# A change to a kernel

A Trainium2 kernel in raw Bass. Each change is traced through the code before it is run; then its result is given, and at the end why.

## The inputs

From the reference program:

~~~python
kernel_name = 'mk_perceiver_d2_seqx_r4_a83f61'
~~~

The reference program's inputs, by name, type and shape:

~~~text
x: float32 [16, 64, 256]
ctx_1024: float32 [16, 1601, 256]
mask_B_ik0: int32 [16]
mask_Bx1xSxS2_fk0: float32 [16, 1, 64, 1601]
L0_xattn_Wq: float32 [256, 256]
L0_xattn_Wk: float32 [256, 256]
L0_xattn_Wv: float32 [256, 256]
L0_xattn_Wo: float32 [256, 256]
L0_attn_time_decay: float32 [256]
L0_attn_time_first: float32 [256]
L0_attn_Wk_t: float32 [256, 256]
L0_attn_Wv_t: float32 [256, 256]
L0_attn_Wr_t: float32 [256, 256]
L0_attn_Wk_c: float32 [1024, 256]
L0_attn_Wv_c: float32 [256, 1024]
L0_attn_Wr_c: float32 [256, 256]
L0_attn_ln1_g: float32 [256]
L0_attn_ln1_b: float32 [256]
L0_attn_ln2_g: float32 [256]
L0_attn_ln2_b: float32 [256]
L0_attn_mix_k: float32 [256]
L0_attn_mix_v: float32 [256]
L0_attn_mix_r: float32 [256]
L0_attn_cmix_k: float32 [256]
L0_attn_cmix_r: float32 [256]
L0_ffn_Wr: float32 [256, 8]
L0_ffn_W1: float32 [8, 256, 1024]
L0_ffn_b1: float32 [8, 1024]
L0_ffn_W2: float32 [8, 1024, 256]
L0_ffn_b2: float32 [8, 256]
L1_xattn_Wq: float32 [256, 256]
L1_xattn_bq: float32 [256]
L1_xattn_Wk: float32 [256, 256]
L1_xattn_bk: float32 [256]
L1_xattn_Wv: float32 [256, 256]
L1_xattn_bv: float32 [256]
L1_xattn_Wo: float32 [256, 256]
L1_xattn_bo: float32 [256]
L1_attn_Wq: float32 [256, 256]
L1_attn_Wk: float32 [256, 128]
L1_attn_Wv: float32 [256, 128]
L1_attn_Wo: float32 [256, 256]
L1_attn_lambda_q1: float32 [8]
L1_attn_lambda_k1: float32 [8]
L1_attn_lambda_q2: float32 [8]
L1_attn_lambda_k2: float32 [8]
L1_attn_rms_w: float32 [16]
L1_ffn_w_router: float32 [256]
L1_ffn_w_block: float32 [256, 256]
~~~

## The kernel

This version passes the check below. Parts that the changes do not touch are left out, as marked.

~~~python
from contextlib import ExitStack
import numpy as np
import concourse.bass as bass
from concourse import mybir
F32 = mybir.dt.float32
F32R = mybir.dt.float32r
ACT = mybir.ActivationFunctionType
ALU = mybir.AluOpType
AX = mybir.AxisListType
P = 128
NB, T, D, KEYS = 16, 64, 256, 1601
TOK = NB * T
NT = TOK // P
HALVES = D // P
BANK = 512
# ... lines 16 to 24 left out
    parts = []
    def put(name, a):
        a = np.asarray(a, np.float32)
        full = np.zeros((P, a.shape[1]), np.float32)
        full[:a.shape[0]] = a
        CONST[name] = (sum(x.shape[1] for x in parts), a.shape[1])
        parts.append(full)
# ... lines 32 to 51 left out
    return np.concatenate(parts, axis=1)
CONSTANTS = shape_constants()
class Chip:
    def __init__(self, nc):
        self.nc, self.used = nc, []
    def sem(self, name):
        self.used.append(self.nc.alloc_semaphore(name))
        return self.used[-1]
# ... lines 60 to 62 left out
        self.used = []
def after(eng, sem, count):
    if not isinstance(count, int) or count > 0:
        eng.wait_ge(sem, count)
def counted(eng, sem):
    at = [0]
    def link(ins):
        at[0] += 1
        ins.then_inc(sem, 1)
        eng.wait_ge(sem, at[0])
    return link
def split_products(nc, out, stat, mov, start, stop):
    (sh, sl), (mh, ml) = stat, mov
    nc.tensor.matmul(out, sh, mh, start=start, stop=False)
    nc.tensor.matmul(out, sh, ml, start=False, stop=False)
    return nc.tensor.matmul(out, sl, mh, start=False, stop=stop)
# ... lines 79 to 81 left out
        block = ctx.enter_context(nc.Block())
        @block.sync
        def _(sp):
            sp.dma_start(chip.x[:, :, :], dram["x"].rearrange("n p c -> p n c")).then_inc(loaded, 16)
            sp.dma_start(chip.const[:, :], dram["constants"]).then_inc(loaded, 16)
            sp.wait_ge(loaded, 32)
def norm_stage(nc, chip, x, y, yT, weights, affine=None, twice=False, more_sync=None, more_pool=None, tag=""):
    with ExitStack() as ctx:
        def sb(name, shape, dt=F32):
            return ctx.enter_context(nc.sbuf_tensor(name + tag, shape, dt))
        def sem(name):
            return chip.sem(name + tag)
# ... lines 94 to 97 left out
        chain, var_ready, std_ready, y_ready = (
            sem("norm_" + n) for n in ("chain", "var_ready", "std_ready", "y_ready"))
        turned, loaded = sem("norm_turned"), sem("norm_loaded")
        block = ctx.enter_context(nc.Block())
        rounds = [(x, y), (y, z)] if twice else [(x, y)]
        @block.sync
        def _(sp):
            for tile, view in weights:
                sp.dma_start(tile, view).then_inc(loaded, 16)
            if more_sync is not None:
                more_sync(sp)
            if weights:
                sp.wait_ge(loaded, 16 * len(weights))
        if more_pool is not None:
            @block.gpsimd
            def _(pool):
                more_pool(pool, loaded)
# ... lines 115 to 158 left out
def chan(w):
    return w.rearrange("(c p) n -> p c n", p=P)
# ... lines 161 to 164 left out
        block = ctx.enter_context(nc.Block())
        @block.sync
        def _(sp):
            cross.load(sp, 0, 2)
            cross.load(sp, 0, 3)
# ... lines 170 to 178 left out
        def _(dve):
            for h in range(HALVES):
                for q in range(2):
                    dve.wait_ge(done, 2 * h + q + 1)
                    nc.vector.tensor_scalar(qT[:, h, BANK * q:BANK * q + BANK], ps[2 * h + q][:, :],
                                            bq[:, h:h + 1], scale, ALU.add, ALU.mult)
        @block.scalar
        def _(act):
            for s in cross.stack:
                for j in range(4):
                    nc.scalar.activation(s[96:P, j, :], chip.cst("one")[96:P, :].to_broadcast([PW, KPAD]), ACT.Copy)
        @block.gpsimd
        def _(pool):
            cross.split(pool, 0, 2)
            cross.split(pool, 0, 3)
class Cross:
    def __init__(self, nc, chip, ctx, ctxT, tag):
        def sb(name, shape, dt=F32):
            return ctx.enter_context(nc.sbuf_tensor(name + tag, shape, dt))
        self.nc, self.ctxT = nc, ctxT
# ... lines 199 to 213 left out
        w, cols = self.width(j), slice(BANK * j, BANK * j + self.width(j))
# ... lines 215 to 250 left out
    RING = 3
# ... lines 252 to 256 left out
        def sb(name, shape, dt=F32):
            return ctx.enter_context(nc.sbuf_tensor(name + tag, shape, dt))
        def sem(name):
            return chip.sem(name + tag)
# ... lines 261 to 266 left out
        parts = sb("max_parts", [P, 4, 4])
# ... lines 268 to 285 left out
        block = ctx.enter_context(nc.Block())
        def even(chunk):
            return cross.width(chunk) + (cross.width(chunk) & 1)
        def rows(tile):
            return min(P, KEYS - P * tile)
# ... lines 291 to 631 left out
        ones = ctx.enter_context(nc.sbuf_tensor("ones" + tag, [1, P], F32))
        block = ctx.enter_context(nc.Block())
# ... lines 634 to 655 left out
def rwkv_stage(nc, chip, dram, tag):
    F = 4 * D
    FC = F // P
    with ExitStack() as ctx:
        def sb(name, shape, dt=F32):
            return ctx.enter_context(nc.sbuf_tensor(name + tag, shape, dt))
        y, shifted = sb("y", [P, NT, D]), sb("shifted", [P, HALVES, NB, T + 1])
        cols = {n: sb(n, [P, HALVES]) for n in ("ln1_g", "ln1_b", "ln2_g", "ln2_b", "time_first")}
# ... lines 664 to 668 left out
            def _(dve):
                nc.vector.memset(shifted[:, :, :, 0:1], 0.0)
# ... lines 671 to 677 left out
        norm_stage(nc, chip, chip.x, y, target, weights, affine=(cols["ln1_g"], cols["ln1_b"]), twice=True, tag=tag)
# ... lines 679 to 684 left out
        now, before = shifted[:, h, :, 1:T + 1], shifted[:, h, :, 0:T]
# ... lines 686 to 688 left out
def time_mix(nc, chip, y, shifted, mixes, first, wt, tag):
    EPS = 1e-8
    with ExitStack() as ctx:
        def sb(name, shape, dt=F32):
            return ctx.enter_context(nc.sbuf_tensor(name + tag, shape, dt))
        def sem(name):
            return chip.sem(name + tag)
        rest = sb("rest", [P, 5, HALVES])
        mixed, part = [sb(f"mixed{i}", [P, HALVES, TOK]) for i in range(3)], sb("part", [P, NB, T])
# ... lines 698 to 703 left out
        chain, mixed_ready, projected, kept = sem("chain"), sem("mixed_ready"), sem("projected"), sem("kept")
# ... lines 705 to 708 left out
        block = ctx.enter_context(nc.Block())
# ... lines 710 to 712 left out
        def _(dve):
# ... lines 714 to 764 left out
            for q in range(NT // 2):
                dve.wait_ge(wkv_turned, q + 1)
                rows = y[:, 2 * q:2 * q + 2, :]
                nc.vector.tensor_tensor(rows, rows, ps[q][:, :].rearrange("p (a c) -> p a c", c=D), ALU.add)
        @block.tensor
        def _(pe):
            for i, n in enumerate(("Wk_t", "Wv_t", "Wr_t")):
                pe.wait_ge(mixed_ready, i + 1)
                for h in range(HALVES):
                    for q in range(2):
                        bank = 4 * (i % 2) + 2 * h + q
# ... lines 776 to 790 left out
        def _(act):
            for i in range(3):
                for h in range(HALVES):
                    for q in range(2):
                        act.wait_ge(projected, 4 * i + 2 * h + q + 1)
                        nc.scalar.activation(kvr[i][:, h, BANK * q:BANK * q + BANK],
                                             ps[4 * (i % 2) + 2 * h + q][:, :],
                                             ACT.Sigmoid if i == 2 else ACT.Copy).then_inc(kept, 1)
            for h in range(HALVES):
                for t, before, f, after in ((e, e_in, ACT.Exp, e_out), (gap, gap_in, ACT.Exp, gap_out),
# ... lines 801 to 804 left out
                    nc.scalar.activation(t[:, :], t[:, :], f).then_inc(after, 1)
def channel_mix(nc, chip, y, shifted, mixes, wrc, wkc, wvc, tag):
    FC = wvc.shape[1]
    with ExitStack() as ctx:
        def sb(name, shape, dt=F32):
            return ctx.enter_context(nc.sbuf_tensor(name + tag, shape, dt))
        def sem(name):
            return chip.sem(name + tag)
        rest, part = sb("crest", [P, 5, HALVES]), sb("cpart", [P, NB, T])
        mixed = [sb(f"cmixed{i}", [P, HALVES, TOK]) for i in range(2)]
        hidden, gate = sb("hidden", [P, FC, TOK]), sb("gate", [P, NT, D])
        pk = [ctx.enter_context(nc.psum_tensor(f"ck{i}{tag}", [P, BANK], F32)) for i in range(4)]
        pv = [ctx.enter_context(nc.psum_tensor(f"cv{i}{tag}", [P, BANK], F32)) for i in range(4)]
        chain, mixed_ready, up, relu, squared = (sem("cchain"), sem("cmixed_ready"), sem("up"), sem("relu"),
                                                 sem("squared"))
        gated, gate_ready, down = sem("gated"), sem("gate_ready"), sem("down")
        block = ctx.enter_context(nc.Block())
        @block.vector
        def _(dve):
# ... lines 824 to 830 left out
            for n in range(NT):
                dve.wait_ge(gate_ready, n // 2 + 1)
                dve.wait_ge(down, 2 * (n // 2) + 2)
# ... lines 834 to 837 left out
        def _(pe):
            pe.wait_ge(mixed_ready, 1)
            for q in range(2):
                for f in range(FC):
# ... lines 842 to 847 left out
                    ins.then_inc(up, 1)
# ... lines 849 to 855 left out
            for n in range(NT):
                if n % 4 == 0:
                    pe.wait_ge(squared, FC * (n // 4 + 1))
                pe.wait_ge(gate_ready, n // 2 + 1)
                for f in range(FC):
                    ins = nc.tensor.matmul(pv[n // 2][:, D * (n % 2):D * (n % 2) + D], hidden[:, f, P * n:P * n + P],
                                           wvc[:, f, :], start=f == 0, stop=f == FC - 1)
                ins.then_inc(down, 1)
        @block.scalar
        def _(act):
            for u in range(2 * FC):
                act.wait_ge(up, u + 1)
                q, f = u // FC, u % FC
                nc.scalar.activation(hidden[:, f, BANK * q:BANK * q + BANK], pk[u % 4][:, :], ACT.Relu).then_inc(relu, 1)
            for i in range(4):
                act.wait_ge(gated, i + 1)
                nc.scalar.activation(gate[:, 2 * i:2 * i + 2, :], pv[i][:, :].rearrange("p (a c) -> p a c", c=D),
                                     ACT.Sigmoid).then_inc(gate_ready, 1)
        @block.gpsimd
        def _(pool):
            for u in range(2 * FC):
# ... lines 877 to 1093 stand in the diff
    with ExitStack() as ctx:
        def sb(name, shape, dt=F32):
            return ctx.enter_context(nc.sbuf_tensor(name + tag, shape, dt))
        def sem(name):
            return chip.sem(name + tag)
        yT, wo = sb("yT", [P, HALVES, TOK]), sb("wo", [P, HALVES, D])
        wq, wk, wv = sb("wq", [P, HALVES, 2 * D]), sb("wk", [P, HALVES, D]), sb("wv", [P, HALVES, P])
        lam, gain = sb("lam", [P, 4, HD]), sb("gain", [P, 2 * HD])
        with nc.sbuf_tensor("y" + tag, [P, NT, D], F32) as y:
            def all_rows(a):
                return a.rearrange("(o d) -> o d", o=1).to_broadcast([P, a.shape[0]])
            weights = [(wq[:, :, :], chan(dram["dWq"])), (wk[:, :, :], chan(dram["dWk"])),
                       (wv[:, :, :], chan(dram["L1_attn_Wv"])), (wo[:, :, :], chan(dram["dWo"])),
                       (gain[:, :], all_rows(dram["L1_attn_rms_w"]))]
            weights += [(lam[:, i, :], all_rows(dram["L1_attn_lambda_" + n])) for i, n in
                        enumerate(("q1", "k1", "q2", "k2"))]
# ... lines 1110 to 1113 left out
        with ExitStack() as c2:
            twice = c2.enter_context(nc.sbuf_tensor("twice" + tag, [P, HALVES, NB, 2, T], F32))
# ... lines 1116 to 1119 left out
            chain, projected, rotated, v_done, lam_in, lam_out, doubled = [
# ... lines 1121 to 1124 left out
            def _(pool):
                for c in range(HALVES):
                    src = yT[:, c, :].rearrange("p (b t) -> p b t", t=T)
                    for a in range(2):
                        nc.gpsimd.tensor_copy(twice[:, c, :, a, :], src).then_inc(doubled, 1)
            @block.tensor
            def _(pe):
                for i in range(3):
                    for q in range(2):
                        for sw in range(2):
                            bank = (4 * i + 2 * q + sw) % 8
# ... lines 1136 to 1153 left out
            def _(dve):
# ... lines 1155 to 1157 left out
                nc.vector.tensor_reduce(ls[:, 0:2], lp[:, :, :], AX.X, ALU.add).then_inc(lam_in, 1)
                for i in range(3):
                    for q in range(2):
                        bank = (4 * i + 2 * q) % 8
# ... lines 1162 to 1179 left out
            def _(act):
                act.wait_ge(lam_in, 1)
                nc.scalar.activation(ls[:, 0:2], ls[:, 0:2], ACT.Exp).then_inc(lam_out, 1)
# ... lines 1183 to 1188 left out
        with ExitStack() as c3:
            sq = c3.enter_context(nc.sbuf_tensor("sq" + tag, [P, NB, P], F32))
            ms = c3.enter_context(nc.sbuf_tensor("ms" + tag, [P, ALL], F32))
            pt = [c3.enter_context(nc.psum_tensor(f"ht{i}{tag}", [P, BANK], F32)) for i in range(4)]
            chain, squared, mean_ready, root, normed, turned = [
# ... lines 1194 to 1208 left out
            def _(dve):
# ... lines 1210 to 1219 left out
                nc.vector.tensor_tensor(groups(heads), groups(heads), gain[:, :].rearrange(
                    "p (o d) -> p o d", o=1).to_broadcast([P, ALL, 2 * HD]), ALU.mult).then_inc(normed, 1)
            @block.tensor
            def _(pe):
                pe.wait_ge(normed, 1)
                for b in range(NB):
                    ins = nc.tensor.transpose(pt[b // 4][:, P * (b % 4):P * (b % 4) + P], heads[:, b, :], chip.ident)
                    if b % 4 == 3:
                        ins.then_inc(turned, 1)
        output_stage(nc, chip, qT, wo, None, None, 0, tag)
def causal_maps(nc, chip, qT, kT, v, heads, unit_weight, tag):
    U, KV, HD = 16, 8, 8
    with ExitStack() as ctx:
        def sb(name, shape, dt=F32):
            return ctx.enter_context(nc.sbuf_tensor(name + tag, shape, dt))
        def sem(name):
            return chip.sem(name + tag)
# ... lines 1237 to 1243 left out
        pt = [ctx.enter_context(nc.psum_tensor(f"dt{i}{tag}", [P, BANK], F32)) for i in range(2)]
        po = [ctx.enter_context(nc.psum_tensor(f"do{i}{tag}", [P, BANK], F32)) for i in range(2)]
        blocks_ready, scored, shifted, exp_done, waits_passed = (sem("blocks_ready"), sem("scored"), sem("shifted"),
# ... lines 1247 to 1249 left out
        block = ctx.enter_context(nc.Block())
        def wide(a):
            return a.rearrange("p (u o) -> p u o", o=1).to_broadcast([P, U, T])
        def bodies(eng, body):
            body(0, 0)
            body(1, 1)
            with eng.Fori(1, NB // 2) as i:
                body(2 * i, 0)
                body(2 * i + 1, 1)
# ... lines 1259 to 1262 left out
            def passed(sem_, count):
                pool.wait_ge(sem_, count)
                pool.sem_inc(waits_passed, 1)
# ... lines 1266 to 1303 left out
            def body(b, par):
                scores(b, par)
                if known(b, 1):
                    values(b - 1, 1 - par)
# ... lines 1308 to 1315 left out
            def body(b, par):
                act.wait_ge(shifted, b + 1)
                nc.scalar.activation(sc[par][:, :, :], sc[par][:, :, :], ACT.Exp).then_inc(exp_done, 1)
                if known(b, 1):
                    move(b - 1, 1 - par)
# ... lines 1321 to 1348 left out
            def body(b, par):
                take(b, par)
                if known(b, 2):
                    keep(b - 2, par)
                if known(b, 1):
                    weigh(b - 1, 1 - par)
# ... lines 1355 to 1358 left out
def depths_stage(nc, chip, dram, tag):
    KEPT = float(int(T * 0.75))
    with ExitStack() as ctx:
        def sb(name, shape, dt=F32):
            return ctx.enter_context(nc.sbuf_tensor(name + tag, shape, dt))
        def sem(name):
            return chip.sem(name + tag)
        y, yT, w, wr = sb("y", [P, NT, D]), sb("yT", [P, HALVES, TOK]), sb("w", [P, HALVES, D]), sb("wr", [P, D])
# ... lines 1367 to 1374 left out
        chain, own_ready, spread, projected, gelus = [sem(n) for n in ("fchain", "own_ready", "spread", "fprojected",
                                                                       "gelus")]
        block = ctx.enter_context(nc.Block())
        def wide(t, n):
            return t[:, :].rearrange("p (n o) -> p n o", o=1).to_broadcast([P, NT, n])
        def table(name):
            return chip.cst(name).rearrange("p (o t) -> p o t", o=1).to_broadcast([P, NT, T])
# ... lines 1382 to 1393 left out
        def _(act):
            for i in range(4):
                act.wait_ge(projected, i + 1)
                nc.scalar.activation(out[:, 2 * i:2 * i + 2, :], pm[i][:, :].rearrange("p (a c) -> p a c", c=D),
                                     ACT.Gelu_apprx_tanh).then_inc(gelus, 1)
        @block.vector
        def _(dve):
# ... lines 1401 to 1404 left out
            nc.vector.tensor_tensor(own[:, :, :], table("own_column"), wide(score, T), ALU.mult).then_inc(own_ready, 1)
# ... lines 1406 to 1423 left out
def cross_stage(nc, chip, dram, layer, tag, mask):
    with ExitStack() as ctx:
        def sb(name, shape, dt=F32):
            return ctx.enter_context(nc.sbuf_tensor(name + tag, shape, dt))
# ... lines 1428 to 1430 left out
        w_step = chip.sem("w_step" + tag)
# ... lines 1432 to 1434 left out
        with ExitStack() as ctx2:
            split = [[ctx2.enter_context(nc.sbuf_tensor(n + tag, [P, HALVES, D], F32R))
                      for n in (w + "_hi", w + "_lo")] for w in ("wk", "wv")]
            with ExitStack() as ctx3:
                y, yT, wq, wk, wv = [ctx3.enter_context(nc.sbuf_tensor(n + tag, [P, *s], F32)) for n, s in
# ... lines 1440 to 1449 left out
                def early_splits(pool, loaded):
# ... lines 1451 to 1456 left out
                    for i, (w, (hi, lo)) in enumerate(zip((wk, wv), split)):
                        nc.gpsimd.tensor_copy(hi[:, :, :], w[:, :, :]).then_inc(w_step, 1)
                        pool.wait_ge(w_step, i + 1)
# ... lines 1460 to 1462 left out
                norm_stage(nc, chip, chip.x, y, lambda h, q: yT[:, h, BANK * q:BANK * q + BANK], weights,
                           more_sync=early_loads, more_pool=early_splits, tag=tag)
# ... lines 1465 to 1470 left out
        block = ctx.enter_context(nc.Block())
        @block.sync
        def _(sp):
            sp.dma_start(out.rearrange("n p c -> p n c"), chip.x[:, :, :]).then_inc(stored, 16)
            sp.wait_ge(stored, 16)
STAGES = "ABCDEF"
def build(nc, dram, out):
    with ExitStack() as ctx:
        chip = Chip(nc)
        chip.x = ctx.enter_context(nc.sbuf_tensor("x", [P, NT, D], F32))
        chip.const = ctx.enter_context(nc.sbuf_tensor("const", list(CONSTANTS.shape), F32))
        chip.cst = lambda name: chip.const[:, CONST[name][0]:CONST[name][0] + CONST[name][1]]
        chip.ident = chip.cst("ident")
# ... lines 1484 to 1488 left out
            rwkv_stage(nc, chip, dram, "_b")
            chip.end_stage()
        if "C" in STAGES:
            experts_stage(nc, chip, dram, "_c")
            chip.end_stage()
        if "D" in STAGES:
            cross_stage(nc, chip, dram, "L1_xattn_", "_d", dram["mask"])
            chip.end_stage()
        if "E" in STAGES:
            differential_stage(nc, chip, dram, "_e")
            chip.end_stage()
        if "F" in STAGES:
            depths_stage(nc, chip, dram, "_f")
        store(nc, chip, out)
COLUMNS = ["L0_attn_" + n for n in ("ln1_g", "ln1_b", "ln2_g", "ln2_b", "time_first", "mix_k", "mix_v", "mix_r",
# ... lines 1504 to 1510 stand in the diff
            o[k] = v
    for k in ("Wk_t", "Wv_t", "Wr_t", "Wk_c", "Wv_c", "Wr_c"):
        o["L0_attn_" + k] = a["L0_attn_" + k].T
    for k in ("Wq", "Wk", "Wv", "Wo"):
        o["L1_xattn_" + k] = a["L1_xattn_" + k].T
    for n in COLUMNS:
        o[n] = a[n].reshape(HALVES, P).T
    o["L0_ffn_b1"] = a["L0_ffn_b1"].reshape(8, 8, P).transpose(0, 2, 1)
    wq = a["L1_attn_Wq"].reshape(D, 8, 2, 2, 8).transpose(0, 2, 1, 3, 4)
    wk = a["L1_attn_Wk"].reshape(D, 8, 2, 8)
    swap = [4, 5, 6, 7, 0, 1, 2, 3]
    o["dWq"] = np.concatenate([wq.reshape(D, D), wq[..., swap].reshape(D, D)], axis=1)
    o["dWk"] = np.concatenate([wk.reshape(D, P), wk[..., swap].reshape(D, P)], axis=1)
    o["dWo"] = a["L1_attn_Wo"].reshape(8, 2, 16, D).transpose(1, 0, 2, 3).reshape(D, D)
    return {k: np.ascontiguousarray(v) for k, v in o.items()}
def kernel(**inputs):
# ... lines 1527 to 1530 left out
    dram = {k: nc.dram_tensor("in_" + k, v.shape, mybir.dt.from_np(v.dtype), kind="ExternalInput").ap()
# ... lines 1532 to 1535 left out
~~~

## The check

Each version is built for the chip and then run in the instruction-level simulator with its race detector on. The run must end, and the outputs must be finite and agree with the reference within bounds. A version can fail by a data race, a semaphore race, a deadlock, NaN or inf, wrong values, a read of memory that it has not written, or a refusal by the build. The simulator fills memory that was never written with NaN and refuses most reads of bytes that still belong to an earlier tile. The race detector takes semaphore waits and drains, with what follows from them, as order. Queue order serves between TensorE's matmuls and transposes, except in the row-tile case below; on another engine it does not order a compute instruction's write after an earlier compute instruction's read, whatever the distance. It also counts as data races, when nothing orders them, two engines on one PSUM bank and 32-partition quadrant, reads included; two matmuls from different row tiles of one tiling mode into one bank and quadrant; and two Pool instructions in which different Q7 cores both read or both write the same 16 partitions, the cores being counted from each operand's start partition. A wait on an engine's compute instruction covers its earlier compute instructions. Most reads of SBUF or PSUM bytes last written under another tensor's name are refused, padding included.

## Change 1, to the kernel above

~~~diff
--- before.py
+++ after.py
@@ -877,217 +877,308 @@
                 pool.wait_ge(relu, u + 1)
                 t = hidden[:, u % FC, BANK * (u // FC):BANK * (u // FC) + BANK]
                 nc.gpsimd.tensor_tensor(t, t, t, ALU.mult).then_inc(squared, 1)
+SLOTS, E, F = 15, 8, 1024
+FC = F // P
+TABLE = {}
+def dispatch_tables():
+    r = np.arange(P)
+    parts = []
+    def put(name, a):
+        a = np.asarray(a, np.float32) * np.ones((P, 1), np.float32)
+        TABLE[name] = (sum(x.shape[1] for x in parts), a.shape[1])
+        parts.append(a)
+    put("below", r[:, None] < r[None, :])
+    put("ones", np.ones((1, P)))
+    put("steps", [[128.0 * k for k in range(E)]])
+    put("lower", [[float(k < e) for e in range(E) for k in range(E)]])
+    put("slot", [[float(s) for s in range(SLOTS)]])
+    put("expert", [[float(e) for e in range(E)]])
+    put("place", [[float(c) for c in range(BANK)]])
+    put("chunk", [[float(BANK * k) for k in range(4)]])
+    put("own_place", 128.0 * np.arange(SLOTS)[None, :] + r[:, None])
+    return np.concatenate(parts, axis=1)
+TABLES = dispatch_tables()
 def experts_stage(nc, chip, dram, tag):
-    E, F = 8, 1024
-    FC = F // P
     w1_d, w2_d, b1_d = dram["L0_ffn_W1"], dram["L0_ffn_W2"], dram["L0_ffn_b1"]
     with ExitStack() as ctx:
         def sb(name, shape, dt=F32):
             return ctx.enter_context(nc.sbuf_tensor(name + tag, shape, dt))
         def sem(name):
             return chip.sem(name + tag)
-        yh, yl = sb("y_hi", [P, HALVES, TOK], F32R), sb("y_lo", [P, HALVES, TOK], F32R)
-        gate, b2 = sb("gate", [P, NT, E]), sb("b2", [E, D])
-        w1r, w2r = sb("w1_raw", [P, HALVES, F]), sb("w2_raw", [P, FC, D])
-        b1 = [sb(f"b1_{i}", [P, FC]) for i in range(2)]
-        w1 = [[sb(f"w1_{n}{i}", [P, HALVES, F], F32R) for n in ("hi", "lo")] for i in range(2)]
-        with ExitStack() as ctx2:
-            y, yT, wr = [ctx2.enter_context(nc.sbuf_tensor(n + tag, [P, *s], F32)) for n, s in
-                         (("y", [NT, D]), ("yT", [HALVES, TOK]), ("wr", [HALVES, E]))]
-            norm_stage(nc, chip, chip.x, y, lambda h, q: yT[:, h, BANK * q:BANK * q + BANK],
-                       [(wr[:, :, :], chan(dram["L0_ffn_Wr"])), (b2[:, :], dram["L0_ffn_b2"])], tag=tag)
-            route(nc, chip, yT, yh, yl, wr, gate, b2, tag)
-        w2 = [[sb(f"w2_{n}{i}", [P, FC, D], F32R) for n in ("hi", "lo")] for i in range(2)]
-        g = [sb(f"g{i}", [P, BANK]) for i in range(2)]
-        gh = [sb(f"g_hi{i}", [P, FC, BANK], F32R) for i in range(2)]
-        gl = [sb(f"g_lo{i}", [P, FC, BANK], F32R) for i in range(2)]
-        hid = [ctx.enter_context(nc.psum_tensor(f"hid{i}{tag}", [P, BANK], F32)) for i in range(4)]
-        out = [ctx.enter_context(nc.psum_tensor(f"eo{i}{tag}", [P, BANK], F32)) for i in range(4)]
-        w1_in, w2_in, w_step, w1_ready, w2_ready, b1_in, waits_passed = (
-            sem("w1_in"), sem("w2_in"), sem("w_step"), sem("w1_ready"), sem("w2_ready"), [sem("b1_in0"), sem("b1_in1")],
-            sem("waits_passed"))
-        hid_done, gelu_done, g_hi_done, g_ready = sem("hid_done"), sem("gelu_done"), sem("g_hi_done"), sem("g_ready")
-        out_done, added = sem("out_done"), sem("added")
-        block = ctx.enter_context(nc.Block())
-        def bodies(eng, body):
-            body(0, 0)
-            with eng.Fori(0, E // 2 - 1) as i:
-                body(2 * i + 1, 1)
-                body(2 * i + 2, 0)
-            body(E - 1, 1)
-        @block.sync
-        def _(sp):
-            def body(e, par):
-                after(sp, w1_ready, e)
-                sp.dma_start(w1r[:, :, :], w1_d[bass.ds(e, 1), :, :].rearrange("a (c p) n -> p (a c) n", p=P)
-                             ).then_inc(w1_in, 16)
-                after(sp, gelu_done, 16 * (e - 1))
-                sp.dma_start(b1[par][:, :], b1_d[bass.ds(e, 1), :, :].rearrange("a p f -> p (a f)")
-                             ).then_inc(b1_in[par], 16)
-                after(sp, w2_ready, e)
-                sp.dma_start(w2r[:, :, :], w2_d[bass.ds(e, 1), :, :].rearrange("a (f p) n -> p (a f) n", p=P)
-                             ).then_inc(w2_in, 16)
-            bodies(sp, body)
-        @block.gpsimd
-        def _(pool):
-            def passed(sem_, count):
-                pool.wait_ge(sem_, count)
-                pool.sem_inc(waits_passed, 1)
-            def body(e, par):
-                passed(w1_in, 16 * e + 16)
-                if not isinstance(e, int) or e >= 2:
-                    passed(hid_done, 16 * (e - 1))
-                nc.gpsimd.tensor_copy(w1[par][0][:, :, :], w1r[:, :, :]).then_inc(w_step, 1)
-                passed(w_step, 2 * e + 1)
-                nc.gpsimd.tensor_tensor(w1[par][1][:, :, :], w1r[:, :, :], w1[par][0][:, :, :].bitcast(F32),
-                                        ALU.subtract).then_inc(w1_ready, 1)
-                passed(w2_in, 16 * e + 16)
-                if not isinstance(e, int) or e >= 2:
-                    passed(out_done, 8 * (e - 1))
-                nc.gpsimd.tensor_copy(w2[par][0][:, :, :], w2r[:, :, :]).then_inc(w_step, 1)
-                passed(w_step, 2 * e + 2)
-                nc.gpsimd.tensor_tensor(w2[par][1][:, :, :], w2r[:, :, :], w2[par][0][:, :, :].bitcast(F32),
-                                        ALU.subtract).then_inc(w2_ready, 1)
-            bodies(pool, body)
-        @block.tensor
-        def _(pe):
-            def up(e, par, part):
-                pe.wait_ge(w1_ready, e + 1)
-                for f in range(FC):
-                    u = 16 * e + FC * part + f
-                    after(pe, gelu_done, u - 3)
-                    for c in range(HALVES):
-                        cols, toks = slice(P * f, P * f + P), slice(BANK * part, BANK * part + BANK)
-                        ins = split_products(nc, hid[f % 4][:, :], (w1[par][0][:, c, cols], w1[par][1][:, c, cols]),
-                                             (yh[:, c, toks], yl[:, c, toks]), c == 0, c == 1)
-                    ins.then_inc(hid_done, 1)
-            def down(e, par, part):
-                pe.wait_ge(w2_ready, e + 1)
-                pe.wait_ge(g_ready, 16 * e + FC * part + FC)
-                for t in range(4):
-                    k = 2 * e + part
-                    pe.wait_ge(added, 4 * k + t + 1)
-                    for f in range(FC):
-                        cols = slice(P * t, P * t + P)
-                        ins = split_products(nc, out[t][:, D * part:D * part + D],
-                                             (gh[part][:, f, cols], gl[part][:, f, cols]),
-                                             (w2[par][0][:, f, :], w2[par][1][:, f, :]), f == 0, f == FC - 1)
-                    ins.then_inc(out_done, 1)
-            def body(e, par):
-                up(e, par, 0)
-                if not (isinstance(e, int) and e == 0):
-                    down(e - 1, 1 - par, 1)
-                up(e, par, 1)
-                down(e, par, 0)
-            bodies(pe, body)
-            down(E - 1, 1, 1)
-        @block.scalar
-        def _(act):
-            def body(e, par):
-                act.wait_ge(b1_in[par], 8 * (e - par) + 16)
-                for part in range(2):
-                    for f in range(FC):
-                        u = 16 * e + FC * part + f
-                        act.wait_ge(hid_done, u + 1)
-                        after(act, g_ready, u - 1)
-                        nc.scalar.activation(g[f % 2][:, :], hid[f % 4][:, :], ACT.Gelu,
-                                             bias=b1[par][:, f:f + 1]).then_inc(gelu_done, 1)
-            bodies(act, body)
-        @block.vector
-        def _(dve):
-            dve.sem_inc(added, 4)
-            def add(e, part):
-                for t in range(4):
-                    k = 2 * e + part
-                    tile = chip.x[:, 4 * part + t, :]
-                    dve.wait_ge(out_done, 4 * k + t + 1)
-                    nc.vector.scalar_tensor_tensor(tile, out[t][:, D * part:D * part + D],
-                                                   gate[:, 4 * part + t, bass.ds(e, 1)], tile, ALU.mult,
-                                                   ALU.add).then_inc(added, 1)
-            def body(e, par):
-                for part in range(2):
-                    for f in range(FC):
-                        u = 16 * e + FC * part + f
-                        dve.wait_ge(gelu_done, u + 1)
-                        nc.vector.tensor_copy(gh[part][:, f, :], g[f % 2][:, :]).then_inc(g_hi_done, 1)
-                        dve.wait_ge(g_hi_done, u + 1)
-                        nc.vector.tensor_tensor(gl[part][:, f, :], g[f % 2][:, :], gh[part][:, f, :].bitcast(F32),
-                                                ALU.subtract).then_inc(g_ready, 1)
-                    if part:
-                        add(e, 0)
-                    elif not (isinstance(e, int) and e == 0):
-                        add(e - 1, 1)
-            bodies(dve, body)
-            add(E - 1, 1)
-def route(nc, chip, yT, yh, yl, wr, gate, b2, tag):
-    E = 8
+        y, yT, wr = sb("y", [P, NT, D]), sb("yT", [P, HALVES, TOK]), sb("wr", [P, HALVES, E])
+        tables, b1, b2 = sb("tables", [P, TABLES.shape[1]]), sb("b1", [P, E, FC]), sb("b2", [E, D])
+        w2, w2_in = sb("w2", [P, E * FC, D]), sem("w2_in")
+        def load_w2(sp):
+            for e in range(E):
+                sp.dma_start(w2[:, FC * e:FC * e + FC, :],
+                             w2_d[e:e + 1, :, :].rearrange("a (f p) n -> p (a f) n", p=P)).then_inc(w2_in, 16)
+        norm_stage(nc, chip, chip.x, y, lambda h, q: yT[:, h, BANK * q:BANK * q + BANK],
+                   [(wr[:, :, :], chan(dram["L0_ffn_Wr"])), (tables[:, :], dram["dispatch_tables"]),
+                    (b2[:, :], dram["L0_ffn_b2"]), (b1[:, :, :], b1_d.rearrange("e p f -> p e f"))],
+                   more_sync=load_w2, tag=tag)
+        dispatched_experts(nc, chip, y, yT, wr, tables, b1, b2, w1_d, w2, w2_in, tag)
+def dispatched_experts(nc, chip, y, yT, wr, tables, b1, b2, w1_d, w2, w2_in, tag):
+    CHUNKS, RING = 4, 3
     with ExitStack() as ctx:
         def sb(name, shape, dt=F32):
             return ctx.enter_context(nc.sbuf_tensor(name + tag, shape, dt))
         def sem(name):
             return chip.sem(name + tag)
-        logits, key, col = sb("logits", [P, NT, E]), sb("key", [P, NT, E]), [sb(f"col{i}", [P, NT]) for i in range(3)]
-        gT = sb("gT", [E, NT, P])
-        pl = ctx.enter_context(nc.psum_tensor("pl" + tag, [P, BANK], F32))
-        pt = [ctx.enter_context(nc.psum_tensor(f"pt{i}{tag}", [P, BANK], F32)) for i in range(2)]
-        pb = [ctx.enter_context(nc.psum_tensor(f"pb{i}{tag}", [P, BANK], F32)) for i in range(4)]
-        chain, logits_done, shifted_l, exps, gate_ready, gate_turned, gate_kept, bias_done, hi_done = [
-            sem(n) for n in ("rchain", "logits_done", "shifted_l", "exps", "gate_ready", "gate_turned", "gate_kept",
-                             "bias_done", "hi_done")]
+        yh, yl = sb("y_hi", [P, NT, D], F32R), sb("y_lo", [P, NT, D], F32R)
+        lg, key, tmp = sb("logits", [P, NT, E]), sb("key", [P, NT, E]), sb("tmp", [P, NT, E])
+        top, best, total, pmax, pos = [sb(n, [P, NT]) for n in ("top", "best", "total", "pmax", "pos")]
+        used, first, before_chunk = sb("used", [P, E]), sb("first", [P, E]), sb("pos_in_chunk", [P, CHUNKS, NT])
+        upto, which, which_int = sb("upto", [P, SLOTS, E]), sb("which", [P, SLOTS]), sb("which_int", [P, SLOTS], mybir.dt.int32)
+        b1_wide, b1_slot = sb("b1_wide", [P, SLOTS, FC * E]), sb("b1_slot", [P, SLOTS, FC])
+        keyT, diag, posT = sb("keyT", [E, NT, P]), sb("diag", [P, NT, P]), sb("posT", [P, TOK])
+        perm = [sb(f"perm{i}", [P, NT // 2, BANK], F32R) for i in range(2)]
+        permT = [sb(f"permT{i}", [P, TOK], F32R) for i in range(2)]
+        ysT = sb("sortedT", [P, HALVES, SLOTS * P])
+        w1 = [sb(f"w1_{i}", [P, HALVES, F]) for i in range(RING)]
+        g = [sb(f"g{i}", [P, FC, P]) for i in range(2)]
+        o = [[sb(f"o_{n}{i}", [P, D], F32R) for n in ("hi", "lo")] for i in range(2)]
+        misc = ctx.enter_context(nc.psum_tensor("misc" + tag, [P, BANK], F32))
+        hid = [ctx.enter_context(nc.psum_tensor(f"hid{i}{tag}", [P, BANK], F32)) for i in range(2)]
+        out = ctx.enter_context(nc.psum_tensor("eo" + tag, [P, 2, D], F32))
+        comb = [ctx.enter_context(nc.psum_tensor(f"comb{i}{tag}", [P, BANK], F32)) for i in range(4)]
+        chain, hi_done, y_split = sem("chain"), sem("hi_done"), sem("y_split")
+        logits_done, shifted, exps, key_ready, counted_all = (
+            sem(n) for n in ("logits_done", "shifted", "exps", "key_ready", "counted_all"))
+        slots_ready, b1_ready, perm_ready, perm_used = (
+            sem(n) for n in ("slots_ready", "b1_ready", "perm_ready", "perm_used"))
+        key_turned, key_kept, diag_ready, pos_spread, pos_kept = (
+            sem(n) for n in ("key_turned", "key_kept", "diag_ready", "pos_spread", "pos_kept"))
+        sorted_done, sorted_kept = sem("sorted_done"), sem("sorted_kept")
+        w1_in = [sem(f"w1_in{i}") for i in range(RING)]
+        up_done, gelu_done, down_done, o_hi_done, o_ready = (
+            sem(n) for n in ("up_done", "gelu_done", "down_done", "o_hi_done", "o_ready"))
+        permT_ready, combined, added = sem("permT_ready"), sem("combined"), sem("added")
         block = ctx.enter_context(nc.Block())
-        def wide(t):
-            return t[:, :].rearrange("p (n o) -> p n o", o=1).to_broadcast([P, NT, E])
+        def table(name):
+            return tables[:, TABLE[name][0]:TABLE[name][0] + TABLE[name][1]]
+        def wide(t, n):
+            return t.rearrange("p (n o) -> p n o", o=1).to_broadcast([P, t.shape[1], n])
+        def rows(t, n):
+            return t.rearrange("p (o c) -> p o c", o=1).to_broadcast([P, n, t.shape[1]])
+        def places(k):
+            return min(BANK, SLOTS * P - BANK * k)
+        logits_bank, counts = misc[:, 0:NT * E], misc[:, NT * E:NT * E + (NT + 1) * E]
+        counts3 = counts.rearrange("p (n e) -> p n e", e=E)
+        @block.sync
+        def _(sp):
+            sp.wait_ge(slots_ready, 1)
+            for s in range(SLOTS):
+                e = sp.value_load(which_int[0:1, s:s + 1], min_val=0, max_val=E - 1)
+                after(sp, up_done, 8 * (s - RING) + 8)
+                sp.dma_start(w1[s % RING][:, :, :], w1_d[bass.ds(e, 1), :, :].rearrange("a (c p) n -> p (a c) n", p=P)
+                             ).then_inc(w1_in[s % RING], 16)
         @block.gpsimd
         def _(pool):
-            nc.gpsimd.tensor_copy(yh[:, :, :], yT[:, :, :]).then_inc(hi_done, 1)
+            nc.gpsimd.tensor_copy(yh[:, :, :], y[:, :, :]).then_inc(hi_done, 1)
             pool.wait_ge(hi_done, 1)
-            nc.gpsimd.tensor_tensor(yl[:, :, :], yT[:, :, :], yh[:, :, :].bitcast(F32), ALU.subtract)
+            nc.gpsimd.tensor_tensor(yl[:, :, :], y[:, :, :], yh[:, :, :].bitcast(F32), ALU.subtract).then_inc(y_split, 1)
         @block.tensor
         def _(pe):
+            def dispatch(k):
+                w = places(k)
+                for piece in range(2):
+                    pe.wait_ge(perm_ready, 2 * k + piece + 1)
+                    if k >= 2 and piece == 0:
+                        pe.wait_ge(sorted_kept, 2 * (k - 2) + 2)
+                    for c in range(HALVES):
+                        for i in range(NT // 2):
+                            n, bank = NT // 2 * piece + i, comb[2 * (k % 2) + c]
+                            nc.tensor.matmul(bank[:, 0:w], yh[:, n, P * c:P * c + P], perm[piece][:, i, 0:w],
+                                             start=n == 0, stop=False)
+                            ins = nc.tensor.matmul(bank[:, 0:w], yl[:, n, P * c:P * c + P], perm[piece][:, i, 0:w],
+                                                   start=False, stop=n == NT - 1)
+                        if piece == 1:
+                            ins.then_inc(sorted_done, 1)
+                        elif c == 1:
+                            ins.then_inc(perm_used, 1)
+            def up(s):
+                pe.wait_ge(w1_in[s % RING], 16 * (s // RING) + 16)
+                if s % 4 == 0:
+                    pe.wait_ge(sorted_kept, 2 * (s // 4) + 2)
+                for f in range(FC):
+                    after(pe, gelu_done, FC * (s - 1) + f + 1)
+                    for c in range(HALVES):
+                        ins = nc.tensor.matmul(hid[f // 4][:, P * (f % 4):P * (f % 4) + P],
+                                               w1[s % RING][:, c, P * f:P * f + P], ysT[:, c, P * s:P * s + P],
+                                               start=c == 0, stop=c == 1)
+                    ins.then_inc(up_done, 1)
+            def down(s, e):
+                pe.wait_ge(gelu_done, FC * s + FC)
+                after(pe, o_ready, s - 1)
+                for f in range(FC):
+                    ins = nc.tensor.matmul(out[:, s % 2, :], g[s % 2][:, f, :],
+                                           w2[:, bass.ds(e * FC + f, 1), :].rearrange("p a n -> p (a n)"),
+                                           start=f == 0, stop=f == FC - 1)
+                ins.then_inc(down_done, 1)
+            def combine(s):
+                pe.wait_ge(permT_ready, s + 1)
+                pe.wait_ge(o_ready, s + 1)
+                for n in range(NT):
+                    bank = comb[n // 2][:, D * (n % 2):D * (n % 2) + D]
+                    nc.tensor.matmul(bank, permT[s % 2][:, P * n:P * n + P], o[s % 2][0][:, :], start=False, stop=False,
+                                     skip_group_check=True)
+                    ins = nc.tensor.matmul(bank, permT[s % 2][:, P * n:P * n + P], o[s % 2][1][:, :], start=False,
+                                           stop=s == SLOTS - 1, skip_group_check=True)
+                    if s == SLOTS - 1 or n == NT - 1:
+                        ins.then_inc(combined, 1)
             for n in range(NT):
                 for c in range(HALVES):
-                    ins = nc.tensor.matmul(pl[:, E * n:E * n + E], yT[:, c, P * n:P * n + P], wr[:, c, :],
+                    ins = nc.tensor.matmul(logits_bank[:, E * n:E * n + E], yT[:, c, P * n:P * n + P], wr[:, c, :],
                                            start=c == 0, stop=c == 1)
             ins.then_inc(logits_done, 1)
-            pe.wait_ge(gate_ready, 1)
+            pe.wait_ge(key_ready, 1)
+            nc.tensor.matmul(counts[:, 0:NT * E], table("below"), key[:, :, :].rearrange("p n e -> p (n e)"),
+                             start=True, stop=False, skip_group_check=True)
             for n in range(NT):
-                ins = nc.tensor.transpose(pt[n // 4][0:E, P * (n % 4):P * (n % 4) + P], gate[:, n, :], chip.ident)
-            ins.then_inc(gate_turned, 1)
-            pe.wait_ge(gate_kept, 2)
+                left = NT - n
+                ins = nc.tensor.matmul(counts3[:, n + 1:NT + 1, :], table("ones"),
+                                       key[:, n:n + 1, :].to_broadcast([P, left, E]), start=False, stop=n == NT - 1,
+                                       skip_group_check=True)
+            ins.then_inc(counted_all, 1)
             for n in range(NT):
-                ins = nc.tensor.matmul(pb[n // 2][:, D * (n % 2):D * (n % 2) + D], gT[:, n, :], b2[:, :],
-                                       start=True, stop=True)
-            ins.then_inc(bias_done, 1)
+                ins = nc.tensor.transpose(hid[n // 4][0:E, P * (n % 4):P * (n % 4) + P], key[:, n, :], chip.ident)
+            ins.then_inc(key_turned, 1)
+            pe.wait_ge(slots_ready, 1)
+            expert = [pe.value_load(which_int[0:1, s:s + 1], min_val=0, max_val=E - 1) for s in range(SLOTS)]
+            pe.wait_ge(y_split, 1)
+            dispatch(0)
+            dispatch(1)
+            pe.wait_ge(diag_ready, 1)
+            pe.wait_ge(key_kept, 2)
+            for i in range(2):
+                ins = nc.tensor.matmul(hid[i][:, :], table("ones"),
+                                       diag[:, 4 * i:4 * i + 4, :].rearrange("p n c -> p (n c)"), start=True, stop=True)
+            ins.then_inc(pos_spread, 1)
+            dispatch(2)
+            dispatch(3)
+            pe.wait_ge(pos_kept, 2)
+            up(0)
+            pe.wait_ge(sorted_kept, 2 * CHUNKS)
+            for n in range(NT):
+                nc.tensor.matmul(comb[n // 2][:, D * (n % 2):D * (n % 2) + D], keyT[:, n, :], b2[:, :],
+                                 start=n % 2 == 0, stop=False, skip_group_check=True)
+            pe.wait_ge(w2_in, 16 * E)
+            for s in range(SLOTS):
+                if s + 1 < SLOTS:
+                    up(s + 1)
+                if s:
+                    combine(s - 1)
+                down(s, expert[s])
+            combine(SLOTS - 1)
         @block.scalar
         def _(act):
-            act.wait_ge(shifted_l, 1)
-            nc.scalar.activation(logits[:, :, :], logits[:, :, :], ACT.Exp).then_inc(exps, 1)
+            def keep_sorted(k):
+                for c in range(HALVES):
+                    act.wait_ge(sorted_done, 2 * k + c + 1)
+                    nc.scalar.activation(ysT[:, c, BANK * k:BANK * k + places(k)], comb[2 * (k % 2) + c][:, 0:places(k)],
+                                         ACT.Copy).then_inc(sorted_kept, 1)
+            def gelu(s):
+                for f in range(FC):
+                    act.wait_ge(up_done, FC * s + f + 1)
+                    if f == 0:
+                        after(act, down_done, s - 1)
+                    nc.scalar.activation(g[s % 2][:, f, :], hid[f // 4][:, P * (f % 4):P * (f % 4) + P], ACT.Gelu,
+                                         bias=b1_slot[:, s, f:f + 1]).then_inc(gelu_done, 1)
+            def keep_hi(s):
+                act.wait_ge(down_done, s + 1)
+                after(act, combined, s - 1)
+                nc.scalar.activation(o[s % 2][0][:, :], out[:, s % 2, :], ACT.Copy).then_inc(o_hi_done, 1)
+            act.wait_ge(shifted, 1)
+            nc.scalar.activation(lg[:, :, :], lg[:, :, :], ACT.Exp).then_inc(exps, 1)
+            act.wait_ge(key_turned, 1)
+            for i in range(2):
+                nc.scalar.activation(keyT[:, 4 * i:4 * i + 4, :], hid[i][0:E, :].rearrange("p (n c) -> p n c", c=P),
+                                     ACT.Copy).then_inc(key_kept, 1)
+            keep_sorted(0)
+            keep_sorted(1)
+            act.wait_ge(pos_spread, 1)
+            for i in range(2):
+                nc.scalar.activation(posT[:, BANK * i:BANK * i + BANK], hid[i][:, :], ACT.Copy).then_inc(pos_kept, 1)
+            keep_sorted(2)
+            keep_sorted(3)
+            act.wait_ge(b1_ready, 1)
+            for s in range(SLOTS):
+                gelu(s)
+                if s:
+                    keep_hi(s - 1)
+            keep_hi(SLOTS - 1)
         @block.vector
         def _(dve):
             link = counted(dve, chain)
+            def permutation(k):
+                w = places(k)
+                for piece in range(2):
+                    if k:
+                        dve.wait_ge(perm_used, k) if piece == 0 else dve.wait_ge(sorted_done, 2 * k)
+                    half = before_chunk[:, k, NT // 2 * piece:NT // 2 * piece + NT // 2]
+                    nc.vector.tensor_tensor(perm[piece][:, :, 0:w], rows(table("place")[:, 0:w], NT // 2), wide(half, w),
+                                            ALU.is_equal).then_inc(perm_ready, 1)
+            def back(s):
+                after(dve, combined, s - 1)
+                nc.vector.tensor_scalar(permT[s % 2][:, :], posT[:, :], table("own_place")[:, s:s + 1], None,
+                                        ALU.is_equal).then_inc(permT_ready, 1)
+            def keep_lo(s):
+                dve.wait_ge(o_hi_done, s + 1)
+                nc.vector.tensor_tensor(o[s % 2][1][:, :], out[:, s % 2, :], o[s % 2][0][:, :].bitcast(F32),
+                                        ALU.subtract).then_inc(o_ready, 1)
             dve.wait_ge(logits_done, 1)
-            link(nc.vector.tensor_copy(logits[:, :, :], pl[:, 0:NT * E].rearrange("p (n e) -> p n e", e=E)))
-            link(nc.vector.tensor_reduce(col[0][:, :], logits[:, :, :], AX.X, ALU.max))
-            nc.vector.tensor_tensor(logits[:, :, :], logits[:, :, :], wide(col[0]), ALU.subtract).then_inc(shifted_l, 1)
+            link(nc.vector.tensor_copy(lg[:, :, :], logits_bank.rearrange("p (n e) -> p n e", e=E)))
+            link(nc.vector.tensor_reduce(top[:, :], lg[:, :, :], AX.X, ALU.max))
+            nc.vector.tensor_tensor(lg[:, :, :], lg[:, :, :], wide(top[:, :], E), ALU.subtract).then_inc(shifted, 1)
             dve.wait_ge(exps, 1)
-            link(nc.vector.tensor_reduce(col[0][:, :], logits[:, :, :], AX.X, ALU.max))
-            link(nc.vector.tensor_reduce(col[1][:, :], logits[:, :, :], AX.X, ALU.add))
-            link(nc.vector.reciprocal(col[1][:, :], col[1][:, :]))
-            link(nc.vector.tensor_tensor(col[1][:, :], col[0][:, :], col[1][:, :], ALU.mult))
-            link(nc.vector.tensor_tensor(key[:, :, :], logits[:, :, :], wide(col[0]), ALU.is_equal))
+            link(nc.vector.tensor_reduce(top[:, :], lg[:, :, :], AX.X, ALU.max))
+            link(nc.vector.tensor_tensor(key[:, :, :], lg[:, :, :], wide(top[:, :], E), ALU.is_equal))
             link(nc.vector.tensor_tensor(key[:, :, :], key[:, :, :], chip.cst("expert_order").rearrange(
                 "p (o e) -> p o e", o=1).to_broadcast([P, NT, E]), ALU.mult))
-            link(nc.vector.tensor_reduce(col[2][:, :], key[:, :, :], AX.X, ALU.max))
-            link(nc.vector.tensor_tensor(key[:, :, :], key[:, :, :], wide(col[2]), ALU.is_equal))
-            nc.vector.tensor_tensor(gate[:, :, :], key[:, :, :], wide(col[1]), ALU.mult).then_inc(gate_ready, 1)
-            dve.wait_ge(gate_turned, 1)
-            for i in range(2):
-                nc.vector.tensor_copy(gT[:, 4 * i:4 * i + 4, :], pt[i][0:E, :].rearrange("p (a c) -> p a c", c=P)
-                                      ).then_inc(gate_kept, 1)
-            dve.wait_ge(bias_done, 1)
-            for i in range(4):
-                rows = chip.x[:, 2 * i:2 * i + 2, :]
-                nc.vector.tensor_tensor(rows, rows, pb[i][:, :].rearrange("p (a c) -> p a c", c=D), ALU.add)
+            link(nc.vector.tensor_reduce(best[:, :], key[:, :, :], AX.X, ALU.max))
+            nc.vector.tensor_tensor(key[:, :, :], key[:, :, :], wide(best[:, :], E), ALU.is_equal).then_inc(key_ready, 1)
+            link(nc.vector.tensor_reduce(total[:, :], lg[:, :, :], AX.X, ALU.add))
+            link(nc.vector.reciprocal(total[:, :], total[:, :]))
+            nc.vector.tensor_tensor(pmax[:, :], top[:, :], total[:, :], ALU.mult)
+            dve.wait_ge(counted_all, 1)
+            link(nc.vector.tensor_tensor(tmp[:, :, :], wide(counts3[:, NT, :], E), rows(table("steps"), E), ALU.is_gt))
+            link(nc.vector.tensor_reduce(used[:, :], tmp[:, :, :], AX.X, ALU.add))
+            link(nc.vector.tensor_tensor(tmp[:, :, :], rows(used[:, :], E),
+                                         table("lower").rearrange("p (e k) -> p e k", k=E), ALU.mult))
+            link(nc.vector.tensor_reduce(first[:, :], tmp[:, :, :], AX.X, ALU.add))
+            link(nc.vector.scalar_tensor_tensor(tmp[:, :, :], rows(first[:, :], NT), 128.0, counts3[:, 0:NT, :],
+                                                ALU.mult, ALU.add))
+            link(nc.vector.tensor_tensor(tmp[:, :, :], tmp[:, :, :], key[:, :, :], ALU.mult))
+            link(nc.vector.tensor_reduce(pos[:, :], tmp[:, :, :], AX.X, ALU.add))
+            link(nc.vector.tensor_tensor(upto[:, :, :], rows(first[:, :], SLOTS), wide(table("slot"), E), ALU.is_le))
+            link(nc.vector.tensor_reduce(which[:, :], upto[:, :, :], AX.X, ALU.add))
+            link(nc.vector.tensor_scalar(which[:, :], which[:, :], -1.0, None, ALU.add))
+            nc.vector.tensor_copy(which_int[:, :], which[:, :]).then_inc(slots_ready, 1)
+            link(nc.vector.tensor_tensor(before_chunk[:, :, :], rows(pos[:, :], CHUNKS), wide(table("chunk"), NT),
+                                         ALU.subtract))
+            permutation(0)
+            permutation(1)
+            nc.vector.tensor_tensor(diag[:, :, :], rows(chip.ident, NT), wide(pos[:, :], P), ALU.mult).then_inc(diag_ready, 1)
+            permutation(2)
+            permutation(3)
+            link(nc.vector.tensor_tensor(upto[:, :, :], rows(table("expert"), SLOTS), wide(which[:, :], E), ALU.is_equal))
+            link(nc.vector.tensor_tensor(
+                b1_wide[:, :, :].rearrange("p s (f e) -> p s f e", e=E),
+                upto[:, :, :].rearrange("p s (f e) -> p s f e", f=1).to_broadcast([P, SLOTS, FC, E]),
+                b1[:, :, :].rearrange("p e (s f) -> p s f e", s=1).to_broadcast([P, SLOTS, FC, E]), ALU.mult))
+            nc.vector.tensor_reduce(b1_slot[:, :, :].rearrange("p s f -> p (s f)"),
+                                    b1_wide[:, :, :].rearrange("p s (f e) -> p (s f) e", e=E), AX.X,
+                                    ALU.add).then_inc(b1_ready, 1)
+            dve.wait_ge(pos_kept, 2)
+            back(0)
+            for s in range(SLOTS):
+                if s + 1 < SLOTS:
+                    back(s + 1)
+                keep_lo(s)
+            for n in range(NT):
+                dve.wait_ge(combined, SLOTS + n)
+                nc.vector.scalar_tensor_tensor(chip.x[:, n, :], comb[n // 2][:, D * (n % 2):D * (n % 2) + D],
+                                               pmax[:, n:n + 1], chip.x[:, n, :], ALU.mult, ALU.add)
 def differential_stage(nc, chip, dram, tag):
     U, S, KV, HD = 16, T, 8, 8
     LAMBDA_INIT = 0.8 - 0.6 * float(np.exp(-0.3 * 12))
@@ -1504,7 +1595,7 @@
                                      "cmix_k", "cmix_r")] + ["L1_xattn_" + n for n in ("bq", "bk", "bv")]
 def laid_out(inputs):
     a = {k: np.asarray(v) for k, v in inputs.items()}
-    o = {"x": a["x"].reshape(NT, P, D), "constants": CONSTANTS, "ctxT": a["ctx_1024"].transpose(0, 2, 1),
+    o = {"x": a["x"].reshape(NT, P, D), "constants": CONSTANTS, "dispatch_tables": TABLES, "ctxT": a["ctx_1024"].transpose(0, 2, 1),
          "mask": a["mask_Bx1xSxS2_fk0"].reshape(NB, T, KEYS)}
     for k, v in a.items():
         if k.startswith(("L0_", "L1_")):
~~~

### Trace

1. The diff, hunk by hunk.
 - Module constants `SLOTS, E, F = 15, 8, 1024`, `FC = 8`, and `dispatch_tables()` build `TABLES`, [128, 882] columns.
 - `experts_stage` now holds y, yT, wr, tables, b1, b2 and all of w2 (`[P, 64, 256]`), with semaphore `w2_in`. The old per-expert loop, its F32R weight splits and `route` are removed with their waits.
 - `dispatched_experts` is new. PSUM is `misc` (1 bank), `hid` (2), `out` (1) and `comb` (4). Its semaphores run from `chain` to `added`, with `w1_in` x3. SP loads w1 by a loaded register, Pool splits y, PE routes, sorts, and runs up/down/combine, ACT does exp, copies and Gelu, and DVE does routing arithmetic and one-hot matrices.
 - `laid_out` adds `dispatch_tables`.

2. Space. PSUM: 1 + 2 + 1 + 4 = 8 banks, exactly all of them. SBUF bytes per partition: x 8192; y and yT 16384; wr, tables, b1, b2 64 + 3528 + 256 + 1024 = 4872; w2 65536; yh, yl 16384; lg/key/tmp, the five columns, used/first, chunk, upto, which pair 768 + 160 + 64 + 128 + 480 + 120 = 1720; b1_wide and b1_slot 4320; keyT, diag, posT 12288; perm 16384; permT 8192; ysT 15360; w1 24576; g 8192; o 4096. The total is 206496. Against about 208 KiB usable, about 6,300 bytes remain for `const`, which is about 1,580 columns. The width of `CONSTANTS` is in left-out lines, so the sum stays open, and nothing printed shows it exceeded.

3. Are the tables and first reads in order? `put` multiplies by `np.ones((P, 1), np.float32)`, so TABLES is float32 and the DMA matches `tables`. Columns are 128 + 128 + 8 + 64 + 15 + 8 + 512 + 4 + 15 = 882. tables, wr, b2 and b1 are in `weights`, waited by `sp.wait_ge(loaded, 16 * len(weights))`. w2 is waited by `pe.wait_ge(w2_in, 16 * E)` = 128 for 8 loads, the full sum. Closed.

4. Is the routing arithmetic right? `below` as stationary gives the number of earlier tokens in the tile. Each `ones` product adds tile n to blocks n+1..8, and n=0 gives `left` = 8, blocks 1..8. The first product's `start=True` clears the whole bank's bits (zero region, Trainium skill, PSUM), so block 8 is overwritten and then accumulated. `used` is ceil(count/128), `first` its exclusive sum, and `pos` is 128*first + rank. At most (1024 + 8*127)/128 = 15.9, so 15 slots suffice. `which` = (number of e with first_e <= s) - 1 lies in 0..7. Empty experts share `first` with the next one, which wins. Values hold.

5. DVE self-hazards: does any result get read before a wait? `top`, `key`, `tmp`, `first` and `which` go through `link`, which waits on `chain`. `key` in its final form raises `key_ready`, and the next `link` wait covers it. `pmax` has no increment of its own, but many later `link` waits precede its use. Closed.

6. The misc bank. PE writes logits, DVE copies them after `logits_done` 1, and PE writes counts after `key_ready` 1, which follows that copy. DVE reads counts after `counted_all`. PE never returns to misc. Closed.

7. Dispatch. `perm_ready` is 2k+piece+1. DVE at k=1 waits `perm_used` 1 for piece 0 and `sorted_done` 2 for piece 1. At k=3 these are 3 and 6, which PE reaches by dispatch(2). Banks `comb[2*(k%2)+c]` at k=2 wait `sorted_kept` 2, at k=3 wait 4. ACT reads comb[0] after `sorted_done` 1 while PE writes comb[1], a different bank. The `hid` detours: key transposes, then ACT copies to `key_kept` 2, then spread, then ACT copies to `pos_kept` 2, then `up(0)`. Each is waited by PE. The unfilled columns of ysT are zeros from the product, not unwritten. Closed.

8. The Gelu hand-off on `hid`. The question: can ACT read a bank that PE is writing? The old ring gave each f its own bank, `hid[f % 4]`. Now PE writes
 `hid[f // 4][:, P * (f % 4):P * (f % 4) + P]`
 and after each f runs `ins.then_inc(up_done, 1)`. ACT does `act.wait_ge(up_done, FC * s + f + 1)` and reads `hid[f // 4][:, P * (f % 4):...]`.
 By hand, s=0: `after(pe, gelu_done, FC * (s - 1) + f + 1)` has counts -7..0, all skipped. PE finishes f=0 (hid[0], columns 0..127), `up_done` = 1, and goes straight on to f=1 (hid[0], columns 128..255). ACT, released at 1 (with `b1_ready` passed), reads hid[0] columns 0..127. No wait puts that read before or after PE's f=1, f=2 or f=3 writes.

9. Might another wait order them? For up(0), ACT first needs `b1_ready`. That orders ACT after DVE work, and DVE's last PE dependence before it is `sorted_done` 6 in permutation(3), which precedes dispatch(3) and up(0) on PE. So nothing covers up(0).
 A middle trip, s=1: PE f=1 waits `gelu_done` 2, which covers the slot-0 read of f=1. ACT reads slot 0's f=2 and f=3 from hid[0], unordered with that write. Also ACT's slot-1 f=0 read waits `up_done` 9 only, while PE is on f=1. At s=14 the counts are 105 + f, the same shape.
 All 128 partitions are touched, so bank and quadrants coincide. The Trainium skill, PSUM, says a different address in the same bank and quadrant still collides, reads included, and that disjoint columns do not help. The suspicion stands: an unordered PE write and ACT read of one bank.

10. `out` bank, two halves of one bank. down(s) follows combine(s-1), which waits `o_ready` s, so keep_hi and keep_lo of s-1 are finished. keep_lo waits `o_hi_done`, and the next keep_hi waits `down_done` s+1. Closed by `pe.wait_ge(o_ready, s + 1)`.

11. Final add. `combined` is 14 after slots 0..13, then 15 + n for tile n of slot 14. DVE waits `SLOTS + n`. At n=0 it reads comb[0] columns 0..255 with `combined` 15 while PE writes n=1 into comb[0] columns 256..511. Nothing orders these, so it is a second fault of the same kind, later.

12. Could it hang first? w1: s=3 waits `up_done` 8, which is slot 0 complete. PE order is up(0), up(1), down(0), up(2), combine(0). ACT gives gelu(0), gelu(1), keep_hi(0). down(0) needs `gelu_done` 8, up(2) needs 9..16 from gelu(1), keep_hi(0) needs `down_done` 1, and combine(0) needs `o_ready` 1 from DVE. No cycle. `back(s)` waits `combined` s-1, met in order.

13. Operands. F32R products pair F32R with F32R, with N of 512, 384 or 256. DVE instructions take one PSUM input each. Pool touches only SBUF. Fifteen registers loaded on PE are not shown to exceed any printed limit. `const` width is the remaining unknown.

14. Weighing. Step 8 holds on every schedule because no wait relates the two accesses. Step 11 repeats it at the end. No deadlock, bad value or unwritten read was found, and a build refusal rests only on unseen lines. The forecast is a PSUM bank conflict between PE and ACT on `hid[0]`, in the first slot's Gelu.

Verdict before the run: it fails with a data race (chance of passing: 3 in 100).

### Result

The version failed with a data race.

~~~text
PsumBankConflict: PSUM bank conflict (core 0): Activation READ(hid0_c) and the earlier PE WRITE(hid0_c) both use PSUM bank 1, partitions 0-31, and nothing orders them: the earlier instruction is PE instruction #8027 and engine Activation is only synchronized with PE instructions through #8021.
Prior Instruction I-17181 :  PE Matmult out=[dt.float32@hid0_c_set+384:[[512, 128], [1, 128]]] in=[dt.float32@sortedT_c_set+1920:[[3840, 128], [1, 128]], dt.float32@w1_0_c_set+1408:[[2048, 128], [1, 128]]] start_tensor_calc=False stop_tensor_calc=True tile_size=(128, 128) tile_position=(0, 0)  update:S[up_done_c]++1
Current Instruction I-18959 : ACT Activation wait:S[up_done_c]>=1 out=[dt.float32@g0_c_set:[[1024, 128], [1, 128]]] in=[dt.float32@hid0_c_set:[[512, 128], [1, 128]], dt.float32@b1_slot_c_set:[[120, 128], [1, 1]], 1, 0] func=ActivationFunctionType.Gelu  update:S[gelu_done_c]++1
~~~

## Trying a fix

Step 8 found this: Activation reads `hid0_c` for f=0 after `up_done_c` 1, synchronized through PE #8021, while PE #8027, at `+384`, writes f=3 into the same bank 1. In this fix the banks alternate, with a wait before reuse. Step 11's identical slip in the final add is mended too.

~~~diff
--- before.py
+++ after.py
@@ -1002,7 +1002,7 @@
                     pe.wait_ge(sorted_kept, 2 * (s // 4) + 2)
                 for f in range(FC):
-                    after(pe, gelu_done, FC * (s - 1) + f + 1)
+                    after(pe, gelu_done, FC * s + f - 1)
                     for c in range(HALVES):
-                        ins = nc.tensor.matmul(hid[f // 4][:, P * (f % 4):P * (f % 4) + P],
+                        ins = nc.tensor.matmul(hid[f % 2][:, P * (f % 4):P * (f % 4) + P],
                                                w1[s % RING][:, c, P * f:P * f + P], ysT[:, c, P * s:P * s + P],
                                                start=c == 0, stop=c == 1)
@@ -1083,5 +1083,5 @@
                     if f == 0:
                         after(act, down_done, s - 1)
-                    nc.scalar.activation(g[s % 2][:, f, :], hid[f // 4][:, P * (f % 4):P * (f % 4) + P], ACT.Gelu,
+                    nc.scalar.activation(g[s % 2][:, f, :], hid[f % 2][:, P * (f % 4):P * (f % 4) + P], ACT.Gelu,
                                          bias=b1_slot[:, s, f:f + 1]).then_inc(gelu_done, 1)
             def keep_hi(s):
@@ -1177,5 +1177,5 @@
                 keep_lo(s)
             for n in range(NT):
-                dve.wait_ge(combined, SLOTS + n)
+                dve.wait_ge(combined, SLOTS + 2 * (n // 2) + 1)
                 nc.vector.scalar_tensor_tensor(chip.x[:, n, :], comb[n // 2][:, D * (n % 2):D * (n % 2) + D],
                                                pmax[:, n:n + 1], chip.x[:, n, :], ALU.mult, ALU.add)
~~~

With u = 8s + f, PE waits for `gelu_done` u-1 before it reuses bank u % 2, so ACT's read of u-2 is finished. The tighter wait makes no cycle: during `up(s + 1)`, ACT needs only `down(s - 1)` and older combines, already issued. The last add waits for 16, 18, 20 and 22, and 22 is the final count of `combined`. No space is added. What remains is a hidden fault in code not yet reached, such as values. Chance of passing: 87 in 100.

The patched version passed the check.

The pass bears out both repairs together, not the final add alone, and the patched version was not run on a chip. It cures the fault: neighbouring f use different banks, and each bank is reused only after its read. PE gives up run-ahead in `up`, from a whole slot of eight f to two. The final add gives up reading tile n while PE works on n + 1 in the same bank.

## Why change 1 failed

The rule, in the stated check and the Trainium skill's PSUM page, is that two engines may not use one bank and quadrant unordered, disjoint columns included.

Before the change, each f of a ring of four had its own bank, `hid[f % 4]`, and PE waited with `after(pe, gelu_done, u - 3)` before reusing it.

A chip would likely be harmed: the page records error 1004 and wrong read data for such overlaps (not run).

The trace in hindsight. Steps 8 and 9 decided it, and both hold. The 206496 bytes, the 882 columns, the counts -7 to 0 and 105 + f, and `combined` 14 and then 15 + n all recount. The runs settle step 2's doubt about the width of `const` and step 13's about registers: the failing version was built and ran as far as the Gelu, and the patched version ran to the end. Step 11's second fault is sound by the code, but no run reported it. In the patched version the wait is for 16 before the first read of comb[0], after both of its halves are written. Step 10 closes properly, through `pe.wait_ge(o_ready, s + 1)`.

To carry over. When a change packs several outputs into one PSUM bank, check that the waits order every access by one engine against every access by another in the same bank and 32-partition quadrant, and not only the accesses to the columns handed over.
